# A change to a kernel

A Trainium2 kernel in Tile. Each change is traced through the code before it is run; then its result is given, and at the end why.

## The inputs

From the reference program:

~~~python
kernel_name = 'mk_gnn_preln_d1_gnn_r8_08bc4e'
_drawn_inputs = setup_inputs
def setup_inputs(seed: int=0):
    np.random.seed(seed)
    _w = jnp.asarray
    def _rec_inputs():
        import jax
        import jax.numpy as jnp
        _gk = jax.random.key(seed)
        x = -0.0003713 + 1 * jax.random.normal(jax.random.fold_in(_gk, 1), (12500, 128), jnp.float32)
        _s = jax.random.randint(jax.random.fold_in(_gk, 2), (200000,), 0, 12500, jnp.int32)
        _d = jax.random.randint(jax.random.fold_in(_gk, 3), (200000,), 0, 12500, jnp.int32)
        _loop = jnp.arange(12500, dtype=jnp.int32)
        src = jnp.concatenate([_s, _d, _loop])
        dst = jnp.concatenate([_d, _s, _loop])
        _o = jnp.argsort(dst, stable=True)
        src = src[_o]
        dst = dst[_o]
        edge_attr_48 = -4.21973e-05 + 0.999841 * jax.random.normal(jax.random.fold_in(_gk, 12), (412500, 48), jnp.float32)
        return (x, src, dst, edge_attr_48)
    x, src, dst, edge_attr_48 = _rec_inputs()
    def _L0_gnn_setup():
        import jax, jax.numpy as jnp
        import numpy as np
        N_NODES = 12500
        N_EDGES = 200000
        NODE_DIM = 128
        EDGE_DIM = 48
        GLOBAL_DIM = 64
        N_GRAPHS = 64
        HIDDEN = 256
        key = jax.random.key(seed)
        ks = jax.random.split(key, 9)
        nodes = jax.random.normal(ks[0], (N_NODES, NODE_DIM), dtype=jnp.float32)
        edges = jax.random.normal(ks[1], (N_EDGES, EDGE_DIM), dtype=jnp.float32)
        edge_index = jax.random.randint(ks[2], (2, N_EDGES), 0, N_NODES, dtype=jnp.int64)
        batch = jnp.sort(jax.random.randint(ks[3], (N_NODES,), 0, N_GRAPHS, dtype=jnp.int64))
        graph_globals = jax.random.normal(ks[4], (N_GRAPHS, GLOBAL_DIM), dtype=jnp.float32)
        in_dim = NODE_DIM + EDGE_DIM + GLOBAL_DIM
        s1 = 1.0 / np.sqrt(in_dim)
        s2 = 1.0 / np.sqrt(HIDDEN)
        W1 = jax.random.uniform(ks[5], (in_dim, HIDDEN), minval=-s1, maxval=s1, dtype=jnp.float32)
        b1 = jax.random.uniform(ks[6], (HIDDEN,), minval=-s1, maxval=s1, dtype=jnp.float32)
        W2 = jax.random.uniform(ks[7], (HIDDEN, NODE_DIM), minval=-s2, maxval=s2, dtype=jnp.float32)
        b2 = jax.random.uniform(ks[8], (NODE_DIM,), minval=-s2, maxval=s2, dtype=jnp.float32)
        return {'nodes': nodes, 'edges': edges, 'edge_index': edge_index, 'batch': batch, 'graph_globals': graph_globals, 'W1': W1, 'b1': b1, 'W2': W2, 'b2': b2}
    _L0_gnn_all = _L0_gnn_setup()
    _L0_gnn_in = {k: v for k, v in _L0_gnn_all.items() if k in ('graph_globals', 'W1', 'b1', 'W2', 'b2')}
    del _L0_gnn_all
    return {'x': x, 'src': src, 'dst': dst, 'edge_attr_48': edge_attr_48, 'L0_gnn_graph_globals': _L0_gnn_in['graph_globals'], 'L0_gnn_W1': _L0_gnn_in['W1'], 'L0_gnn_b1': _L0_gnn_in['b1'], 'L0_gnn_W2': _L0_gnn_in['W2'], 'L0_gnn_b2': _L0_gnn_in['b2']}
def setup_inputs(seed=0):
    import zlib
    import numpy as np
    out = dict(_drawn_inputs(seed))
    spreads = {}
    factors = {'L0_gnn_b1': 4.149}
    for name, (base, spread) in spreads.items():
        noise = np.random.default_rng([zlib.crc32(name.encode()), seed]).standard_normal(out[name].shape)
        drawn = base * np.exp(spread * noise) if base else spread * noise
        out[name] = jnp.asarray(drawn.astype(out[name].dtype))
    for name, factor in factors.items():
        out[name] = (out[name] * factor).astype(out[name].dtype)
    return out
~~~

## The kernel

This version passes the check below. Parts that the changes do not touch are left out, as marked.

~~~python
from contextlib import ExitStack
import concourse.bass as bass
import concourse.tile as tile
from concourse import mybir
from concourse.bass import ds
from concourse._compat import with_exitstack
F32 = mybir.dt.float32
I32 = mybir.dt.int32
AF = mybir.ActivationFunctionType
OP = mybir.AluOpType
AX = mybir.AxisListType
DVE = mybir.EngineType.DVE
LANDED = mybir.DependencyInfo(mybir.DependencyClass.Sync, mybir.DependencyReason.DATA)
PSUM = bass.MemoryType.PSUM
P = 128
EPS = 1e-5
@with_exitstack
def kernel_body(
# ... lines 19 to 21 left out
    dst: bass.AP,
    edge_attr: bass.AP,
    graph_globals: bass.AP,
    W1: bass.AP,
    b1: bass.AP,
    W2: bass.AP,
    b2: bass.AP,
    out: bass.AP,
):
    nc = tc.nc
    N, D = x.shape
    E, DE = edge_attr.shape
    G = graph_globals.shape[1]
    H = W1.shape[1]
# ... lines 36 to 64 stand in the diff
        return max(0, min(N - 1, centre(s) + SLACK))
    blocks = []
    n0 = 0
    if N % (4 * P):
        assert N % (4 * P) % 2 == 0 and N % (4 * P) <= 2 * P
        blocks.append((0, N % (4 * P) // 2, 2))
        n0 = N % (4 * P)
    while n0 < N:
        r = 4 if N - n0 > 4 * P else 2
        blocks.append((n0, P, r))
        n0 += r * P
    NBL = len(blocks)
    ready = [max(s for s in range(NS) if low(s) - BEFORE < a + m * r) for a, m, r in blocks]
    parts = [(0, 4 * CS)]
    while parts[-1][0] + parts[-1][1] < NCH:
        c0 = parts[-1][0] + parts[-1][1]
        parts.append((c0, min(P, NCH - c0)))
    const = ctx.enter_context(tc.tile_pool(name="const", bufs=1))
    rel = const.tile([P, NCH, T], F32)
    relt = const.tile([P, T], F32)
    aggT = const.tile([HI + DE, N + WG], F32)
    at_i = const.tile([1, NSP], I32)
    bad = const.tile([1, 1], I32)
    ident = const.tile([P, P], F32)
# ... lines 89 to 92 left out
    overp = const.tile([P, 1], F32)
    w1h = const.tile([D, H], F32)
    w1a = const.tile([P, H], F32)
    w1u = const.tile([G, H], F32)
    w2 = const.tile([P, NH, D], F32)
    b1_sb = const.tile([P, NH], F32)
    u = const.tile([G, 1], F32)
    b2_sb = const.tile([P, D], F32)
    bias = const.tile([P, NH], F32)
    def load_edges(e, c, n):
# ... lines 103 to 109 stand in the diff
        k = m - m % 16
# ... lines 111 to 117 stand in the diff
        mp = fast.enter_context(tc.tile_pool(name="mlp", bufs=2))
        ps_agg = fast.enter_context(tc.tile_pool(name="ps_agg", bufs=2, space=PSUM))
        ps_p = fast.enter_context(tc.tile_pool(name="ps_p", bufs=2, space=PSUM))
        ps_t = fast.enter_context(tc.tile_pool(name="ps_t", bufs=1, space=PSUM))
# ... lines 122 to 128 stand in the diff
        devc = one.tile([1, NSP], F32)
        pos = one.tile([P, NS, 2], F32)
        wcol = one.tile([P, 2], F32)
        wi = one.tile([P, 1], I32)
        perm = one.tile([P, CH, P // CH], F32)
        quarter = one.tile([P, CH], F32)
        same_c = one.tile([P, CH, W], F32)
        same_h = one.tile([P, P // CH], F32)
        NSB = 3
        sums = [one.tile([P, 2, P], F32, name=f"sums{i}") for i in range(NSB)]
        edges, onehots, places, banks_s, banks_p = ({} for _ in range(5))
        xs, scale, shift, xbs, ht, hids, pos_o, outs, banks, dsts = ({} for _ in range(10))
        def load_dst(i):
            c0, rows = parts[i]
            di = dp.tile([P, CE], I32, name="di")
            now = nc.sync.dma_start(di[:rows], dst[c0 * CE:(c0 + rows) * CE].rearrange("(c e) -> c e", e=CE))
            if i > 1:
                few(now)
            dsts[i] = di
# ... lines 148 to 194 stand in the diff
        def spread_dst(i, h):
            c0, rows = parts[i]
# ... lines 197 to 209 stand in the diff
            c0, rows = parts[i]
            outside(dsts[i][0][:rows], rows, CE, 4 * i)
            n, s0 = rows // CS, c0 // CS
            outside(pos[:, s0:s0 + n].rearrange("p s h -> p (s h)"), P, 2 * n, 4 * i + 2, overp)
        flight = []
        def few(now):
            if len(flight) == FLIGHT:
# ... lines 217 to 226 stand in the diff
                nc.vector.tensor_tensor(
                    oh[:k, a:b], iota[:k, None, :W].to_broadcast([k, b - a, W]),
                    r[:, :, None].to_broadcast([k, b - a, W]), OP.is_equal)
# ... lines 230 to 237 stand in the diff
            else:
# ... lines 239 to 262 stand in the diff
                                    pos[:, s, :, None].to_broadcast([P, 2, WP]), OP.is_equal)
            places[s] = po
# ... lines 265 to 282 stand in the diff
            xv = xt.rearrange("p r d -> p (r d)")[:, :r * D]
            for p0, p1 in by_rows(m):
                now = nc.sync.dma_start(xv[p0:p1], rows_of(x, a + p0 * r, p1 - p0, r))
            if j > 1:
                few(now)
            xs[j] = xt
        def stats(j):
            a, m, r = blocks[j]
            st = mp.tile([P, 4, 6], F32, name="st")
            mv = mp.tile([P, 4, 2], F32, name="mv", bufs=3)
# ... lines 293 to 297 left out
        def root(j):
            a, m, r = blocks[j]
            st, mv = scale[j]
            sc = mp.tile([P, 4], F32, name="sc4", bufs=3)
            nc.scalar.activation(sc[:m, :r], mv[:m, :r, 1], AF.Sqrt, bias=eps[:m])
            scale[j] = sc, mv
        def factors(j):
            a, m, r = blocks[j]
            sc, mv = scale[j]
            sh = mp.tile([P, 4], F32, name="sh4", bufs=3)
            nc.vector.reciprocal(sc[:m, :r], sc[:m, :r])
            nc.vector.scalar_tensor_tensor(sh[:m, :r], mv[:m, :r, 0], -1.0, sc[:m, :r], OP.mult, OP.mult)
            scale[j], shift[j] = sc, sh
        def plus_b2(j):
            a, m, r = blocks[j]
            xb = mp.tile([P, 4, D], F32, name="xb", bufs=4)
            nc.gpsimd.tensor_tensor(xb[:m, :r], xs[j][:m, :r], b2_sb[:m, None, :].to_broadcast([m, r, D]), OP.add)
            xbs[j] = xb
        def normal(j):
            a, m, r = blocks[j]
            xn = mp.tile([P, 4, D], F32, name="xn")
# ... lines 319 to 322 left out
        def turn(j):
            a, m, r = blocks[j]
            pt = ps_t.tile([P, 512], F32, name="pt")
            for q in range(r):
                nc.tensor.transpose(pt[:, q * m:(q + 1) * m], ht[j][:m, q], ident[:m, :m])
            ht[j] = pt
        def keep(j):
            a, m, r = blocks[j]
            hT = mp.tile([P, 4 * P], F32, name="hT")
            nc.scalar.copy(hT[:, :m * r].rearrange("d (p r) -> d r p", r=r),
                           ht[j][:, :m * r].rearrange("d (r p) -> d r p", r=r))
            ht[j] = hT
        def bank_is_shared(j):
            return blocks[j][1] * blocks[j][2] <= 256 and j < NBL - 1
        def bank(j, h):
# ... lines 338 to 344 stand in the diff
            n, small, ph = bank(j, h)
            nc.tensor.matmul(ph, w1h[:, h * P:(h + 1) * P], ht[j][:, :n], start=(h == 0 or not small),
                             stop=False, skip_group_check=True)
            hids[j, h] = ph
        def first_a(j):
            a, m, r = blocks[j]
            n = m * r
            for q in range(0, n, 256):
                w = min(256, n - q)
                for h in range(NH):
                    c = BEFORE + a + q
                    k = slice(0, DE) if bank_is_shared(j) else slice(HI * h, HI * h + DE)
                    nc.tensor.matmul(hids[j, h][:, q:q + w], w1a[k, h * P:(h + 1) * P], aggT[k, c:c + w],
                                     start=False, stop=True, skip_group_check=True)
        def relu(j):
            a, m, r = blocks[j]
            hids[j] = mp.tile([P, NH, 4, P], F32, name="hid")
            for h in range(NH):
                to, ph = hids[j][:, h, :r, :m], hids.pop((j, h)).rearrange("h (p r) -> h r p", r=r)
                if h and j >= NBL - 2:
                    nc.vector.tensor_scalar(to, ph, bias[:, h:h + 1], 0.0, OP.add, OP.max)
                else:
                    nc.scalar.activation(to, ph, AF.Relu, bias=bias[:, h:h + 1])
        def second(j, q0):
            a, m, r = blocks[j]
            if q0 == 0:
                pool, name = (ps_p, "pp") if j == NBL - 1 else (ps_o, "po")
                pos_o[j] = pool.tile([P, 512], F32, name=name).rearrange("p (r d) -> p r d", r=4)
            for q in range(q0, q0 + 2):
                for h in range(NH):
                    nc.tensor.matmul(pos_o[j][:m, q], hids[j][:, h, q, :m], w2[:, h], start=(h == 0), stop=(h == NH - 1))
        def result(j):
            a, m, r = blocks[j]
            ot = mp.tile([P, 4, D], F32, name="ot", bufs=3)
            nc.vector.tensor_tensor(ot[:m, :r], pos_o[j][:m, :r], xbs[j][:m, :r], OP.add)
            outs[j] = ot
        def store(j):
            a, m, r = blocks[j]
            ov = outs[j].rearrange("p r d -> p (r d)")[:, :r * D]
            queue = nc.gpsimd if j < NBL - 2 else nc.sync
            for p0, p1 in by_rows(m):
                queue.dma_start(rows_of(out, a + p0 * r, p1 - p0, r), ov[p0:p1])
        def load_weights():
            nc.gpsimd.dma_start(w1h, W1[0:D])
            nc.gpsimd.dma_start(w1a[0:DE], W1[D:D + DE])
            nc.gpsimd.dma_start(w1a[HI:K2], W1[D:D + DE])
            nc.gpsimd.dma_start(w1u, W1[D + DE:D + DE + G])
            with nc.allow_non_contiguous_dma(reason="a few hundred numbers, once"):
                nc.gpsimd.dma_start(b1_sb, b1.rearrange("(a p) -> p a", p=P))
                nc.gpsimd.dma_start(u, graph_globals[0:1].rearrange("a g -> g a"))
            nc.gpsimd.dma_start(w2, W2.rearrange("(a p) d -> p a d", p=P))
            nc.gpsimd.dma_start(b2_sb, b2[None, :].to_broadcast([P, D]))
        def bias_of_globals():
            pv = ps_o.tile([P, 512], F32, name="po")
            for h in range(NH):
                nc.tensor.matmul(pv[:, h:h + 1], w1u[:, h * P:(h + 1) * P], u, start=True, stop=True)
            nc.vector.tensor_tensor(bias, pv[:, :NH], b1_sb, OP.add)
        def deviation():
# ... lines 403 to 425 stand in the diff
        def verdict():
# ... lines 427 to 436 stand in the diff
            nc.vector.memset(perm, 0.0)
            nc.vector.memset(ones, 1.0)
            nc.gpsimd.affine_select(out=ident, in_=ident, compare_op=OP.not_equal, fill=1.0, base=0,
                                    pattern=[[-1, P]], channel_multiplier=1)
            nc.gpsimd.iota(iota, pattern=[[1, P]], base=0, channel_multiplier=0,
                           allow_small_or_imprecise_dtypes=True)
            nc.gpsimd.affine_select(out=perm, in_=perm, compare_op=OP.not_equal, fill=1.0, base=0,
                                    pattern=[[-1, CH], [-CH, P // CH]], channel_multiplier=1)
# ... lines 445 to 451 stand in the diff
                nc.gpsimd.memset(etail, 0.0)
                nc.gpsimd.memset(relt, -1.0)
            def zero(i):
                nc.gpsimd.memset(aggT[:, i * zw:min((i + 1) * zw, aggT.shape[1])], 0.0)
            zero(0)
            nc.vector.memset(eps, EPS)
            nc.vector.memset(over, float(1 - W))
            nc.vector.memset(overp, float(1 - WP))
            nc.vector.memset(chk, 0.0)
            warm = one.tile([P, 1], F32)
            nc.scalar.activation(warm, eps, AF.Sqrt, bias=eps)
            def spare():
                ph = ps_h.tile([P, 512], F32, name="ph")
                nc.tensor.matmul(ph, ones, iota[:, None, :].to_broadcast([P, 4, P]), start=True, stop=True)
# ... lines 466 to 470 left out
            nc.vector.tensor_reduce(quarter, perm, AX.X, OP.add)
            nc.vector.tensor_copy(same_c, quarter[:, :, None].to_broadcast([P, CH, W]))
            nc.vector.tensor_reduce(same_h, perm.rearrange("k c a -> k a c"), AX.X, OP.add)
            nc.vector.tensor_single_scalar(wi, wi, W - 1, OP.bitwise_and)
            nc.vector.tensor_scalar(wcol[:, 0:1], wi, float(SECOND), None, OP.add)
            nc.vector.tensor_copy(wcol[:, 1:2], wi)
            own_and_ref(0)
            for t in sums:
# ... lines 479 to 481 left out
            load_dst(1)
            load_x(0)
# ... lines 484 to 486 left out
            load(2, 1)
            load_x(1)
            for s in range(3, AHEAD):
                load(s, 0)
                load(s, 1)
            onehot(0)
            onehot(1)
            load_weights()
            todo = {}
            def at(k, f, *a):
# ... lines 497 to 520 stand in the diff
            for j in range(NW):
                r = blocks[j][2]
# ... lines 523 to 539 stand in the diff
                at(k - 4, factors, j)
                at(k - 4, plus_b2, j)
                at(k - 2, normal, j)
            at(where["a", 0] - 2, bias_of_globals)
            taken = {where["turn", j] for j in range(NBL)}
            def apart(k, f, *a):
                while k - 1 in taken or k in taken or k + 1 in taken:
                    k -= 1
                taken.add(k)
                at(k, f, *a)
                return k
            at(0, shift_dst, 1)
            at(2, spread_dst, 1, 0)
            at(2, spread_dst, 1, 1)
            at(2, middles, 0)
            at(4, own_and_ref, 1)
            at(6, middles, 1)
            at(10, check_dst, 0)
            at(12, check_dst, 1)
# ... lines 559 to 586 stand in the diff
                if s < LATE:
                    for p in now:
                        place(p)
                if s > 0 and s + AHEAD - 1 < NS:
                    load(s + AHEAD - 1, 0)
                    load(s + AHEAD - 1, 1)
                for f, a in todo.pop(2 * s, []):
                    f(*a)
                if s < LATE:
                    for p in now:
                        add(p)
                for f, a in todo.pop(2 * s + 1, []):
                    f(*a)
                if s >= LATE:
                    for p in now:
                        place(p)
                        add(p)
                aggregate(s, 0)
                aggregate(s, 1)
                keep_sums(s)
                if s == 1:
                    place_columns(0)
                if s > 0:
# ... lines 610 to 629 stand in the diff
    isbad = nc.values_load(bad[0:1, 0:1], min_val=0, max_val=1,
                           skip_runtime_bounds_check_because="clamped to 0..1 on the chip")
    with tc.If(isbad >= 1):
        WA = HI
        BA = 100
        assert N % BA == 0
        with tc.tile_pool(name="any", bufs=1) as ap, tc.tile_pool(
            name="ps_any", bufs=1, space=PSUM
        ) as pp:
            lo_row = ap.tile([1, NCH + 1], I32, name="lo_row")
            hi_row = ap.tile([1, NCH + 1], I32, name="hi_row")
            nc.gpsimd.memset(aggT, 0.0)
            def limits(df, rows, c0):
                sp = ap.tile([P, 2], F32, name="sp")
                nc.vector.tensor_reduce(sp[:rows, 0:1], df, AX.X, OP.min)
                nc.vector.tensor_reduce(sp[:rows, 1:2], df, AX.X, OP.max)
                nc.vector.tensor_scalar(sp[:rows], sp[:rows], 0.0, float(N - 1), OP.max, OP.min)
                for s, row in ((0, lo_row), (1, hi_row)):
                    pr = pp.tile([1, P], F32, name="pr")
                    nc.tensor.transpose(pr[:, :rows], sp[:rows, s:s + 1], ident[:rows, :rows])
                    nc.vector.tensor_copy(row[:, c0:c0 + rows], pr[:, :rows])
                return sp
            for c0 in range(0, NCH, P):
                rows = min(P, NCH - c0)
                di = ap.tile([P, CE], I32, name="di2")
                nc.sync.dma_start(di[:rows], dst[c0 * CE:(c0 + rows) * CE].rearrange("(c e) -> c e", e=CE))
                df = ap.tile([P, CE], F32, name="df2")
                nc.vector.tensor_copy(df[:rows], di[:rows])
                sp = limits(df[:rows], rows, c0)
                nc.vector.tensor_scalar(df[:rows], df[:rows], sp[:rows, 0:1], None, OP.subtract)
                dv = df.rearrange("c (p t) -> c t p", t=T)
                for t in range(T):
                    pt = pp.tile([P, P], F32, name="pt2")
                    nc.tensor.transpose(pt[:, :rows], dv[:rows, t, :], ident[:rows, :rows])
                    nc.scalar.copy(rel[:, c0:c0 + rows, t], pt[:, :rows])
            ta = NCH * CE
            d1 = ap.tile([1, TAIL], I32, name="d1")
            nc.sync.dma_start(d1, dst[None, ta:E])
            f1 = ap.tile([1, TAIL], F32, name="f1")
# ... lines 669 to 677 stand in the diff
                                         skip_runtime_bounds_check_because="clamped to 0..N-1 on the chip")
                          for row in (lo_row, hi_row)]
                r = ap.tile([P, T], F32, name="r")
                nc.vector.tensor_scalar(r[:k], r_view, float(WA), None, OP.add)
                with tc.For_i(lo, hi + 1, WA) as at:
                    at = nc.s_assert_within(at, 0, N - 1, skip_runtime_bounds_check_because="at most hi")
                    nc.vector.tensor_scalar(r[:k], r[:k], float(-WA), None, OP.add)
                    oh = ap.tile([P, T, WA], F32, name="oh2")
                    nc.vector.tensor_tensor(oh[:k], iota[:k, None, :WA].to_broadcast([k, T, WA]),
                                            r[:k, :, None].to_broadcast([k, T, WA]), OP.is_equal)
                    ps = pp.tile([DE, WA], F32, name="ps2")
                    for t in range(T):
                        nc.tensor.matmul(ps, e[:k, t * DE:(t + 1) * DE], oh[:k, t, :],
                                         start=(t == 0), stop=(t == T - 1))
                    to = aggT[:DE, ds(at + BEFORE, WA)]
                    nc.vector.tensor_tensor(to, to, ps, OP.add)
            with tc.For_i(0, NCH, 1) as c:
                e = ap.tile([P, T * DE], F32, name="e2")
# ... lines 696 to 701 stand in the diff
                xt = ap.tile([P, D], F32, name="xt2")
                nc.sync.dma_start(xt[:BA], x[ds(a, BA)])
                st = ap.tile([P, 6], F32, name="st2")
                mv = ap.tile([P, 2], F32, name="mv2")
                sc = ap.tile([P, 1], F32, name="sc2")
                sh = ap.tile([P, 1], F32, name="sh2")
                nc.vector.bn_stats(st[:BA], xt[:BA])
                nc.vector.bn_aggr(mv[:BA], st[:BA])
                nc.scalar.activation(sc[:BA], mv[:BA, 1:2], AF.Sqrt, bias=eps[:BA])
                nc.vector.reciprocal(sc[:BA], sc[:BA])
                nc.vector.scalar_tensor_tensor(sh[:BA], mv[:BA, 0:1], -1.0, sc[:BA], OP.mult, OP.mult)
                xn = ap.tile([P, D], F32, name="xn2")
                nc.scalar.activation(xn[:BA], xt[:BA], AF.Relu, bias=sh[:BA], scale=sc[:BA])
                pt = pp.tile([P, P], F32, name="pt2")
                nc.tensor.transpose(pt[:, :BA], xn[:BA], ident[:BA, :BA])
                hT = ap.tile([P, BA], F32, name="hT2")
                nc.scalar.copy(hT, pt[:, :BA])
                ag = ap.tile([P, BA], F32, name="ag2")
                nc.vector.tensor_copy(ag[:DE], aggT[:DE, ds(a + BEFORE, BA)])
                hid = ap.tile([P, NH, BA], F32, name="hid2")
                for h in range(NH):
                    ph = pp.tile([P, BA], F32, name="ph2")
                    nc.tensor.matmul(ph, w1h[:, h * P:(h + 1) * P], hT, start=True, stop=False)
                    nc.tensor.matmul(ph, w1a[:DE, h * P:(h + 1) * P], ag[:DE], start=False, stop=True)
                    nc.scalar.activation(hid[:, h], ph, AF.Relu, bias=bias[:, h:h + 1])
                po = pp.tile([P, D], F32, name="po2")
                for h in range(NH):
                    nc.tensor.matmul(po[:BA], hid[:, h], w2[:, h], start=(h == 0), stop=(h == NH - 1))
                ot = ap.tile([P, D], F32, name="ot2")
                nc.vector.tensor_tensor(ot[:BA], po[:BA], xt[:BA], OP.add)
                nc.vector.tensor_tensor(ot[:BA], ot[:BA], b2_sb[:BA], OP.add)
                nc.sync.dma_start(out[ds(a, BA)], ot[:BA])
_INS = ["x", "dst", "edge_attr_48", "L0_gnn_graph_globals", "L0_gnn_W1", "L0_gnn_b1", "L0_gnn_W2", "L0_gnn_b2"]
_OUTS = [((12500, 128), "float32")]
def kernel(**inputs):
# ... lines 737 to 743 left out
    for name in _INS:
        a = _np.ascontiguousarray(inputs[name])
        arrays[f"in_{name}_dram"] = a
        args.append(nc.dram_tensor(f"in_{name}_dram", a.shape, _mybir.dt.from_np(a.dtype), kind="ExternalInput").ap())
    for i, (shape, dtype) in enumerate(_OUTS):
        dt = _mybir.dt.from_np(_np.dtype(dtype))
        args.append(nc.dram_tensor(f"out_{i}_dram", shape, dt, kind="ExternalOutput").ap())
# ... lines 751 to 755 left out
~~~

## The check

Each version is built for the chip and then run in the instruction-level simulator with its race detector on. The run must end, and the outputs must be finite and agree with the reference within bounds. A version can fail by a data race, a semaphore race, a deadlock, NaN or inf, wrong values, a read of memory that it has not written, or a refusal by the build. The simulator fills memory that was never written with NaN and refuses most reads of bytes that still belong to an earlier tile. Tile gives a tile its slot at its first write; tiles of one tag take their slots in the order in which the code first writes them, while other ready work may be reordered; a deadlock over slots is found when the kernel is built.

## Change 1, to the kernel above

~~~diff
--- before.py
+++ after.py
@@ -36,29 +36,30 @@
     NH = H // P
     HI = 64
     K2 = HI + DE
-    T = 6
+    T = 7
     CE = P * T
     W = 32
     CH = P // W
     CS = 2 * CH
     ES = CS * CE
-    BEFORE, SECOND, WP = 118, 102, 116
+    BEFORE = SECOND = 118
+    WP = P
     WG = SECOND + WP
     NCH = E // CE
     NSF = NCH // CS
     TAIL = E - NCH * CE
     NS = NSF + 1
-    assert NCH == NSF * CS + 1 and TAIL % T == 0 and 0 < TAIL
-    TP = TAIL // T
-    PER = 11
+    assert NCH == NSF * CS + CH and 0 < TAIL
+    TT = next(t for t in range(1, T + 1) if TAIL % t == 0 and TAIL // t <= P)
+    TP = TAIL // TT
+    PER = 5
     SPAN = ES * N * PER // E
     EACH = -(-SPAN // PER)
     NSP = -(-NS // PER) * PER
-    HALF = (2 * CH + 1) * CE * N // (2 * E)
-    LAST = (2 * NCH - 1) * CE * N // (2 * E)
+    HALF = CH * CE * N // E
     SLACK = 47
     def centre(s):
-        return SPAN * (s // PER) + EACH * (s % PER) + HALF if s < NSF else LAST
+        return SPAN * (s // PER) + EACH * (s % PER) + HALF
     def low(s):
         return max(0, min(N - 1, centre(s) - SLACK))
     def high(s):
@@ -103,7 +104,7 @@
         return nc.sync.dma_start(
             e[:, :n], edge_attr[c * CE:(c + n) * CE].rearrange("(c p t) d -> p c (t d)", p=P, t=T))
     def load_tail(e):
-        nc.sync.dma_start(e[:TP], edge_attr[NCH * CE:E].rearrange("(p t) d -> p (t d)", t=T))
+        nc.sync.dma_start(e[:TP, :TT * DE], edge_attr[NCH * CE:E].rearrange("(p t) d -> p (t d)", t=TT))
     def rows_of(ap, a, m, r):
         return ap[a:a + m * r].rearrange("(p r) d -> p (r d)", r=r)
     def by_rows(m):
@@ -111,7 +112,7 @@
         return [(0, k)] + ([(k, m)] if k < m else [])
     fast = ExitStack()
     with fast:
-        ep = fast.enter_context(tc.tile_pool(name="edges", bufs=22))
+        ep = fast.enter_context(tc.tile_pool(name="edges", bufs=18))
         ohp = fast.enter_context(tc.tile_pool(name="oh", bufs=3))
         dp = fast.enter_context(tc.tile_pool(name="dst", bufs=2))
         xp = fast.enter_context(tc.tile_pool(name="x", bufs=5))
@@ -122,7 +123,7 @@
         ps_h = fast.enter_context(tc.tile_pool(name="ps_h", bufs=2, space=PSUM))
         ps_o = fast.enter_context(tc.tile_pool(name="ps_o", bufs=1, space=PSUM))
         one = fast.enter_context(tc.tile_pool(name="once", bufs=1))
-        NCK = 4 * len(parts) + 2
+        NCK = 4 * len(parts) + 4
         chk = one.tile([P, NCK + 1], F32)
         cen = one.tile([1, NSP], F32)
         dev = one.tile([1, NSP], F32)
@@ -148,47 +149,46 @@
         def shift_dst(i):
             c0, rows = parts[i]
             di = dsts[i]
-            sub = dp.tile([P, 1], F32, name="sub")
-            mid = dp.tile([P, 1], F32, name="mid")
-            nc.vector.tensor_scalar(sub[:rows], di[:rows, CE // 2:CE // 2 + 1], float(-W // 2), None, OP.add)
+            first = dp.tile([P, 1], F32, name="first")
+            nc.vector.tensor_copy(first[:rows], di[:rows, 0:1])
             df = dp.tile([P, CE], F32, name="df")
-            nc.vector.tensor_scalar(df[:rows], di[:rows], sub[:rows], None, OP.subtract)
-            nc.vector.tensor_scalar(mid[:rows], sub[:rows], float(W // 2), None, OP.add)
-            dsts[i] = df, mid
+            nc.vector.tensor_scalar(df[:rows], di[:rows], first[:rows], None, OP.subtract)
+            dsts[i] = df, first
         def own_and_ref(i):
             n, rows = parts[i][1] // CS, parts[i][1]
-            df, mid = dsts[i]
+            df, first = dsts[i]
+            m = rows // CH
             a = dp.tile([P, P // CH], F32, name="own")
-            nc.vector.tensor_scalar(a[:rows, :2 * n], same_h[:rows, :2 * n], mid[:rows], None, OP.mult)
+            nc.vector.tensor_scalar(a[:rows, :m], same_h[:rows, :m], first[:rows], None, OP.mult)
             b = dp.tile([P, P // CS, 2], F32, name="ref")
             nc.vector.tensor_scalar(
                 b[:rows, :n], perm[:rows, 0].rearrange("k (s h) -> k s h", h=2)[:, :n, 1:2].to_broadcast([rows, n, 2]),
-                mid[:rows], -1.0, OP.mult, OP.mult)
-            dsts[i] = df, mid, a, b
+                first[:rows], -1.0, OP.mult, OP.mult)
+            dsts[i] = df, first, a, b
         def middles(i):
             c0, rows = parts[i]
             n = rows // CS
             s0 = c0 // CS
-            _, mid, a, b = dsts[i]
+            _, first, a, b = dsts[i]
+            m = rows // CH
             pt = ps_t.tile([P, 512], F32, name="pt") if i else ps_o.tile([P, 512], F32, name="po")
-            nc.tensor.matmul(pt[:, :2 * n], same_c[:rows].rearrange("k c w -> k (c w)"), a[:rows, :2 * n],
+            nc.tensor.matmul(pt[:, :m], same_c[:rows].rearrange("k c w -> k (c w)"), a[:rows, :m],
                              start=True, stop=False, skip_group_check=True)
             nc.tensor.matmul(pt[:, :2 * n], ones[:rows], b[:rows, :n].rearrange("k s h -> k (s h)"),
                              start=False, stop=True, skip_group_check=True)
             row = P
-            nc.tensor.matmul(pt[0:1, row:row + n], mid[:rows],
+            nc.tensor.matmul(pt[0:1, row:row + n], first[:rows],
                              perm[:rows, 0].rearrange("k (s h) -> k s h", h=2)[:, :n, 1], start=False, stop=True,
                              skip_group_check=True)
-            m = n
-            if i == len(parts) - 1:
-                nc.tensor.matmul(pt[0:1, row + n:row + n + 1], mid[:rows], perm[:rows, 0, 2 * n:2 * n + 1],
-                                 start=False, stop=True, skip_group_check=True)
-                m = n + 1
             nc.vector.tensor_tensor(pos[:, s0:s0 + n], pt[:, :2 * n].rearrange("p (s h) -> p s h", h=2),
                                     wcol[:, None, :].to_broadcast([P, n, 2]), OP.add)
-            r = slice(s0, s0 + m)
+            if m > 2 * n:
+                nc.vector.tensor_tensor(pos[:, NSF, 0:1], pt[:, 2 * n:m], wcol[:, 0:1], OP.add)
+            put_at(slice(s0, s0 + n), pt[0:1, row:row + n])
+        def put_at(r, nodes):
+            m = r.stop - r.start
             mf = dp.tile([1, P], F32, name="mf")
-            nc.vector.tensor_tensor(dev[:, r], pt[0:1, row:row + m], cen[:, r], OP.subtract)
+            nc.vector.tensor_tensor(dev[:, r], nodes, cen[:, r], OP.subtract)
             nc.vector.tensor_scalar(devc[:, r], dev[:, r], float(-SLACK), float(SLACK), OP.max, OP.min)
             nc.vector.tensor_tensor(mf[:, :m], devc[:, r], cen[:, r], OP.add)
             nc.vector.tensor_scalar(at_i[:, r], mf[:, :m], 0.0, float(N - 1), OP.max, OP.min)
@@ -197,13 +197,14 @@
             dv = dsts[i][0].rearrange("c (p t) -> c t p", t=T)
             pool, name = ((ps_o, "po"), (ps_h, "ph"))[i] if h and i < 2 else (ps_t, "pt")
             pt = pool.tile([P, 512], F32, name=name)
-            for t in range(3):
-                nc.tensor.transpose(pt[:, t * rows:(t + 1) * rows], dv[:rows, 3 * h + t, :], ident[:rows, :rows])
+            t0, n = ((0, 4), (4, T - 4))[h]
+            for t in range(n):
+                nc.tensor.transpose(pt[:, t * rows:(t + 1) * rows], dv[:rows, t0 + t, :], ident[:rows, :rows])
             nc.scalar.copy(
-                rel[:, c0:c0 + rows, 3 * h:3 * h + 3].rearrange("p c t -> p t c"),
-                pt[:, :3 * rows].rearrange("p (t c) -> p t c", t=3))
+                rel[:, c0:c0 + rows, t0:t0 + n].rearrange("p c t -> p t c"),
+                pt[:, :n * rows].rearrange("p (t c) -> p t c", t=n))
         def outside(v, n, m, col, most=over):
-            sc = mp.tile([P, CE], F32, name="sc")
+            sc = mp.tile([P, CE], F32, name="sc", bufs=1)
             nc.scalar.activation(sc[:n, :m], v, AF.Relu, scale=-1.0, accum_out=chk[:n, col:col + 1])
             nc.scalar.activation(sc[:n, :m], v, AF.Relu, bias=most[:n], accum_out=chk[:n, col + 1:col + 2])
         def check_dst(i):
@@ -217,10 +218,13 @@
                 tc.add_manual_dep(now.ins, flight.pop(0).ins.name, LANDED, reason="few loads under way")
             flight.append(now)
         def load(s, h):
-            for c in range(CH * h, CH * (h + 1), 2) if s < NSF else range(2 * h, 2, 2):
+            if s == NSF and h:
+                edges[s].append(etail)
+                return
+            for c in range(CH * h, CH * (h + 1), 2):
                 e = ep.tile([P, 2, T * DE], F32, name="e")
-                few(load_edges(e, s * CS + c, 2 if s < NSF else 1))
-                edges.setdefault(s, []).extend([e[:, 0], e[:, 1] if s < NSF else etail])
+                few(load_edges(e, s * CS + c, 2))
+                edges.setdefault(s, []).extend([e[:, 0], e[:, 1]])
         def onehot(s):
             oh = ohp.tile([P, CS * T, W], F32, name="oh")
             def compare(k, a, b, r):
@@ -230,8 +234,8 @@
             def chunks(a, b):
                 compare(P, a * T, b * T, rel[:, s * CS + a:s * CS + b, :].rearrange("p c t -> p (c t)"))
             if s == NSF:
-                chunks(0, 1)
-                compare(P, T, 2 * T, relt)
+                chunks(0, CH)
+                compare(P, CH * T, CH * T + TT, relt[:, :TT])
             elif s < 2:
                 chunks(0, CH)
                 chunks(CH, CS)
@@ -239,24 +243,21 @@
                 chunks(0, CS)
             onehots[s] = oh
         def aggregate(s, h):
-            whole = s < NSF
+            left = s == NSF and h
             if h == 0:
                 banks_s[s] = ps_agg.tile([P, 512], F32, name="ps")[:, :2 * DE].rearrange("p (h f) -> p h f", h=2)
-                if not whole:
-                    return
             ps, es, oh = banks_s[s], edges[s], onehots[s]
-            for t in range(T):
-                for q in range(CH) if whole else range(2):
-                    c = CH * h + q if whole else q
+            for t in range(TT if left else T):
+                for q in range(1 if left else CH):
+                    c = CH * h + q
                     nc.tensor.matmul(
                         ps[W * q:W * (q + 1), h], oh[:, c * T + t], es[c][:, t * DE:(t + 1) * DE],
-                        start=(t == 0 and (h == 0 or not whole)), stop=(t == T - 1), skip_group_check=True)
+                        start=(t == 0 and h == 0), stop=(t == (TT if left else T) - 1), skip_group_check=True)
         def keep_sums(s):
-            h = slice(0, 2) if s < NSF else slice(1, 2)
-            k = P if s < NSF else 2 * W
-            to = sums[s % NSB].rearrange("p h (u f) -> p h u f", u=2)[:k, h, :, :DE]
             ps = banks_s.pop(s)
-            nc.scalar.copy(to, ps[:k, h, None, :].to_broadcast([k, h.stop - h.start, 2, DE]))
+            for k, h in ((P, slice(0, 2)),) if s < NSF else ((P, slice(0, 1)), (W, slice(1, 2))):
+                to = sums[s % NSB].rearrange("p h (u f) -> p h u f", u=2)[:k, h, :, :DE]
+                nc.scalar.copy(to, ps[:k, h, None, :].to_broadcast([k, h.stop - h.start, 2, DE]))
         def place_columns(s):
             po = ohp.tile([P, 2, WP], F32, name="place")
             nc.vector.tensor_tensor(po, iota[:, None, :WP].to_broadcast([P, 2, WP]),
@@ -265,18 +266,16 @@
         def place(s):
             banks_p[s] = pp = ps_p.tile([P, 512], F32, name="pp")
             po = places.pop(s)
-            whole = s < NSF
-            k = P if whole else 2 * W
-            for h in range(2) if whole else (1,):
+            for h in range(2):
+                k = W if s == NSF and h else P
                 nc.tensor.matmul(pp[:HI + DE, SECOND * h:SECOND * h + WP], sums[s % NSB][:k, h, :HI + DE], po[:k, h],
-                                 start=(h == 0 or not whole), stop=(h == 1), skip_group_check=True)
+                                 start=(h == 0), stop=(h == 1), skip_group_check=True)
         def add(s):
             _, v = nc.values_load_multi_w_load_instructions(
                 at_i[0:1, s:s + 1], engines=[DVE], min_val=low(s), max_val=high(s),
                 skip_runtime_bounds_check_because="clamped to these on the chip")
-            a = 0 if s < NSF else SECOND
-            to = aggT[:, ds(v[0] + a, WG - a)]
-            nc.vector.tensor_tensor(to, to, banks_p.pop(s)[:HI + DE, a:WG], OP.add)
+            to = aggT[:, ds(v[0], WG)]
+            nc.vector.tensor_tensor(to, to, banks_p.pop(s)[:HI + DE, :WG], OP.add)
         def load_x(j):
             a, m, r = blocks[j]
             xt = xp.tile([P, 4, D], F32, name="xt")
@@ -338,7 +337,7 @@
             n = blocks[j][1] * blocks[j][2]
             small = bank_is_shared(j)
             if h == 0 or not small:
-                pool, name = (ps_t, "pt") if j == NBL - 2 else (ps_h, "ph")
+                pool, name = (ps_agg, "ps") if j == NBL - 2 else (ps_h, "ph")
                 banks[j] = pool.tile([P, 512], F32, name=name)
             return n, small, banks[j][:, 256 * h * small:256 * h * small + n]
         def first_h(j, h):
@@ -403,23 +402,24 @@
             nc.vector.tensor_tensor(dev[:, :NS], dev[:, :NS], devc[:, :NS], OP.subtract)
             nc.vector.tensor_tensor(devc[:, :NS], dev[:, :NS], dev[:, :NS], OP.mult)
             nc.vector.tensor_reduce(chk[0:1, NCK:NCK + 1], devc[:, :NS], AX.X, OP.max)
-        tail_di = one.tile([P, T], I32)
+        tail_di = one.tile([P, TT], I32)
         tail_md = one.tile([P, 1], I32)
         etail = one.tile([P, T * DE], F32)
         def load_tail_dst():
             ta = NCH * CE
-            at = ta - CE // 2
             load_tail(etail)
-            with nc.allow_non_contiguous_dma(reason="84 numbers, once"):
-                nc.sync.dma_start(tail_di[:TP], dst[ta:E].rearrange("(p t) -> p t", t=T))
-                nc.sync.dma_start(tail_md[:TP], dst[None, at:at + 1].to_broadcast([TP, 1]))
+            with nc.allow_non_contiguous_dma(reason="some hundred numbers, once"):
+                nc.sync.dma_start(tail_di[:TP], dst[ta:E].rearrange("(p t) -> p t", t=TT))
+                nc.sync.dma_start(tail_md, dst[None, ta:ta + 1].to_broadcast([P, 1]))
         def tail_dst():
-            sub = one.tile([P, 1], F32)
-            nc.vector.tensor_scalar(sub[:TP], tail_md[:TP], float(-W // 4), None, OP.add)
-            nc.vector.tensor_scalar(relt[:TP], tail_di[:TP], sub[:TP], None, OP.subtract)
-            outside(relt[:TP], TP, T, 4 * len(parts))
-            nc.vector.tensor_copy(pos[:, NSF], wcol[:, 1:2].to_broadcast([P, 2]))
-            nc.vector.tensor_scalar(pos[W:2 * W, NSF], pos[W:2 * W, NSF], float(W // 4), None, OP.add)
+            first = one.tile([P, 1], F32)
+            nc.vector.tensor_copy(first, tail_md)
+            nc.vector.tensor_scalar(relt[:TP, :TT], tail_di[:TP], first[:TP], None, OP.subtract)
+            outside(relt[:TP, :TT], TP, TT, 4 * len(parts))
+            nc.vector.tensor_scalar(pos[:, NSF, 0:1], pos[:, NSF, 0:1], first, None, OP.subtract)
+            nc.vector.tensor_copy(pos[:, NSF, 1:2], wcol[:, 1:2])
+            outside(pos[:, NSF], P, 2, 4 * len(parts) + 2, overp)
+            put_at(slice(NSF, NS), first[0:1])
         worst = one.tile([P, 1], F32)
         def worst_of_all():
             nc.vector.tensor_reduce(worst, chk, AX.X, OP.max)
@@ -427,10 +427,10 @@
             pv = ps_t.tile([P, 512], F32, name="pt")
             nc.tensor.matmul(pv[0:1, :1], worst, ones[:, 0:1], start=True, stop=True)
             nc.vector.tensor_scalar(bad, pv[0:1, :1], 0.0, 1.0, OP.max, OP.min)
-        AHEAD = 5
+        AHEAD = 4
         EARLY = 2
         FLIGHT = 5
-        LATE = NS - 8
+        LATE = NS - 7
         with tc.manual_schedule():
             load_dst(0)
             nc.vector.memset(ident, 0.0)
@@ -445,7 +445,6 @@
             nc.gpsimd.iota(wi, pattern=[[0, 1]], base=0, channel_multiplier=1)
             nc.gpsimd.iota(cen, pattern=[[SPAN, NSP // PER], [EACH, PER]], base=HALF, channel_multiplier=0,
                            allow_small_or_imprecise_dtypes=True)
-            nc.gpsimd.memset(cen[:, NSF:NS], float(LAST))
             ZN = 16
             zw = -(-aggT.shape[1] // ZN)
             def clear_tail():
@@ -497,24 +496,26 @@
                 todo.setdefault(max(0, k), []).append((f, a))
             def placed(s):
                 return min(s + 2, max(LATE, s + 1))
-            SHARE, LAST_SHARE = 1.05, 1.3
+            SHARE, LAST_SHARE = 1.25, 1.5
             NW = NBL - 2
             where, room = {}, {}
             def piece(name, j, k, us, *fs):
                 k = max(k, piece.last)
-                while room.setdefault(k, (SHARE if k < 2 * NS - 28 else LAST_SHARE) + min(0.5, room.get(k - 1, 0.0))) < us / 2:
+                while room.setdefault(k, (SHARE if k < 2 * NS - 24 else LAST_SHARE) + min(0.5, room.get(k - 1, 0.0))) < us / 2:
                     k += 1
                 room[k] -= us
                 piece.last = where[name, j] = k
                 for f, a in fs:
                     at(k, f, *a)
             piece.last = 0
+            def behind(name, j):
+                return where[name, j] // 2 * 2 + 2
             def turned(j):
                 k = 8 + 3 * j if j < 2 else 2 * placed(ready[j]) - 2
                 piece("turn", j, k, 0.16 * blocks[j][2], (turn, (j,)), (keep, (j,)))
             def hidden_x(j):
                 us = 0.22 * blocks[j][2]
-                piece("h0", j, where["turn", j] + 2, us, (first_h, (j, 0)))
+                piece("h0", j, behind("turn", j), us, (first_h, (j, 0)))
                 piece("h1", j, where["h0", j], us, (first_h, (j, 1)))
             turned(0)
             hidden_x(0)
@@ -523,17 +524,19 @@
                 piece("a", j, 2 * placed(ready[j]) + (4 if j == 0 else 2), 0.27 * r, (first_a, (j,)), (relu, (j,)))
                 if j + 1 < NW:
                     turned(j + 1)
-                for q in range(0, r, 2):
-                    piece("o", j, where["a", j] + 2, 0.9, (second, (j, q)))
+                for q in range(0, r, 2) if j + 1 < NW else ():
+                    piece("o", j, behind("a", j), 0.9, (second, (j, q)))
                 if j + 1 < NW:
                     hidden_x(j + 1)
-                at(where["o", j] + 1, result, j)
-                at(where["o", j] + 1, store, j)
-            where["turn", NBL - 2], where["turn", NBL - 1] = where["turn", NW - 1] + 2, where["turn", NW - 1] + 4
+                    at(where["o", j] + 1, result, j)
+                    at(where["o", j] + 1, store, j)
+            for j in (NBL - 2, NBL - 1):
+                where["turn", j] = behind("turn", j - 1)
+            assert where["a", NW - 1] < 2 * NS and where["turn", NBL - 1] < 2 * NS
             for j in range(NBL):
                 k = where["turn", j]
                 if j > 1:
-                    at(k - 20, load_x, j)
+                    at(k - 17, load_x, j)
                 near = j < 2
                 at(k - (6 if near else 8), stats, j)
                 at(k - (4 if near else 6), root, j)
@@ -559,28 +562,26 @@
             for k in range(1, 10, 2):
                 at(k, spare)
             for i in range(2, len(parts)):
-                need = 2 * (parts[i][0] // CS)
+                need = 2 * (parts[i][0] // CS - (4 if i == len(parts) - 1 else 0))
                 k = apart(need - 4, middles, i)
                 at(k + 2, check_dst, i)
                 k = apart(k - 1, spread_dst, i, 1)
                 k = apart(k - 1, spread_dst, i, 0)
                 at(k - 2, own_and_ref, i)
                 at(k - 4, shift_dst, i)
-                at(k - 16, load_dst, i)
-            at(2 * (NS - 44), clear_tail)
-            at(2 * (NS - 40), load_tail_dst)
-            at(2 * (NS - 20), tail_dst)
-            at(2 * (NS - 10), deviation)
-            at(2 * (NS - 9), worst_of_all)
-            apart(2 * (NS - 7), verdict)
+                at(k - 14, load_dst, i)
+            at(2 * (NS - 38), clear_tail)
+            at(2 * (NS - 34), load_tail_dst)
+            k = apart(2 * (NS - 6), verdict)
+            at(k - 2, worst_of_all)
+            at(k - 4, deviation)
+            at(k - 6, tail_dst)
             for i in range(1, ZN):
                 at(2 * (min(s for s in range(NS) if high(s) + WG > i * zw) - 2), zero, i)
             x1, x2 = NBL - 2, NBL - 1
             for j in (x1, x2):
                 at(where["turn", j], turn, j)
                 at(where["turn", j], keep, j)
-            for h in range(NH):
-                at(where["turn", x2] + 2, first_h, x1, h)
             assert placed(ready[x1]) < NS
             for s in range(NS):
                 now = [p for p in range(NS) if placed(p) == s]
@@ -610,20 +611,26 @@
                     place_columns(s)
                 if s + EARLY < NS:
                     onehot(s + EARLY)
+            first_h(x1, 0)
+            first_h(x1, 1)
             first_h(x2, 0)
             first_h(x2, 1)
+            place(NS - 1)
+            add(NS - 1)
             for k in sorted(todo):
                 for f, a in todo.pop(k):
                     f(*a)
+            second(NW - 1, 0)
             first_a(x1)
             relu(x1)
-            place(NS - 1)
-            add(NS - 1)
+            first_a(x2)
+            relu(x2)
+            second(NW - 1, 2)
+            result(NW - 1)
+            store(NW - 1)
             second(x1, 0)
             result(x1)
             store(x1)
-            first_a(x2)
-            relu(x2)
             second(x2, 0)
             result(x2)
             store(x2)
@@ -669,9 +676,10 @@
             nc.vector.tensor_copy(f1, d1)
             sp = limits(f1, 1, NCH)
             nc.vector.tensor_scalar(f1, f1, sp[0:1, 0:1], None, OP.subtract)
-            for t in range(T):
+            nc.vector.memset(relt, -1.0)
+            for t in range(TT):
                 pt = pp.tile([P, P], F32, name="pt2")
-                nc.tensor.transpose(pt[:TP, :1], f1.rearrange("c (p t) -> c t p", t=T)[:, t, :], ident[:1, :1])
+                nc.tensor.transpose(pt[:TP, :1], f1.rearrange("c (p t) -> c t p", t=TT)[:, t, :], ident[:1, :1])
                 nc.scalar.copy(relt[:TP, t:t + 1], pt[:TP, :1])
             def windows(e, r_view, c, k):
                 lo, hi = [nc.values_load(row[0:1, c], min_val=0, max_val=N - 1,
@@ -696,6 +704,7 @@
                 nc.sync.dma_start(e, edge_attr[ds(c * CE, CE)].rearrange("(p t) d -> p (t d)", t=T))
                 windows(e, rel[:, ds(c, 1), :].rearrange("p c t -> p (c t)"), ds(c, 1), P)
             e = ap.tile([P, T * DE], F32, name="e3")
+            nc.vector.memset(e, 0.0)
             load_tail(e)
             windows(e, relt[:TP], slice(NCH, NCH + 1), TP)
             with tc.For_i(0, N, BA) as a:
~~~

### Trace

1. Hunks in order.
   - Constants: `T = 7`, `BEFORE = SECOND = 118`, `WP = P`, `TT`, `PER = 5`, new asserts, no `LAST`.
   - `load_tail`: now `TT` edges per partition.
   - Pools: `edges` goes from 22 to 18 slots; `NCK` is `4 * len(parts) + 4`.
   - `shift_dst`, `own_and_ref`, `middles`, `put_at`: offsets come from each chunk's first node; `pos[:, NSF, 0:1]` is written here.
   - `spread_dst` splits 4+3; `sc` gets one slot.
   - `load`, `onehot`, `aggregate`, `keep_sums`, `place`, `add`: the last step holds four chunks and the tail.
   - `bank`: block NBL-2 moves from tag `pt` to `ps`.
   - Tail loading and `tail_dst` are rewritten; `AHEAD = 4`, `LATE = NS - 7`.
   - `cen` memset goes; piece budgets, timings and the end order change.
   - Fallback: `relt` and `e3` are memset; the tail uses `TT`.

2. Constants. CE = 896, NCH = 460, NSF = 57, NS = 58; 460 = 57*8+4 satisfies the assert. TAIL = 340, so TT = 4 and TP = 85. SPAN = 1086, EACH = 218, HALF = 108, NSP = 60. centre(57) = 11946+436+108 = 12490; the true first node of the tail is about 412160/33 = 12489.7. The iota gives `cen[57]` the same value, so the removed memset is not missed.

3. Window arithmetic. WG = 246, so `aggT` has 12746 columns. `add` reaches at most 12499+246 = 12745, in bounds. Column SECOND is the reference node. The second half places at 118..245, the first at 0..127; both fit a bank. `start=(h == 0)` clears the bits, columns 118..127 add, and 128..245 overwrite. All 246 columns that `add` reads are written.

4. Does the data stay inside the windows? A chunk spans about 27 nodes of W = 32. The first chunk starts about 109 nodes before the reference, leaving about 9; the last first-half chunk ends near 118-27+31 = 122 of 127. Deviations are about one or two nodes. An excess is caught by `outside` and taken by the fallback branch.

5. `middles`, parts (0,32), (32,128), (160,128), (288,128), (416,44). For the last, n = 5 and m = 11. The first matmul writes columns 0..10, the second subtracts the reference in 0..9, and the third writes 128..132 where the bits are clear. Column 10 plus `wcol[:, 0:1]` goes to `pos[:, 57, 0:1]`; `tail_dst` subtracts the tail's first node. Column 1 becomes `wcol[:, 1:2]`, which is right for the 32 rows used.

6. Could `tail_dst` precede that write? `middles(4)` starts from 96-4 = 92 and only moves earlier. `verdict` starts from 104. The turns fall near 94, 98, 102 and 106, so `apart` leaves it near 104 or 100. `tail_dst` is then at 94 or later, `deviation` at k-4 follows it, and `place_columns(57)` comes at s = 57.

7. Last step. `load(57, 0)` gives four entries from chunks 456..459; `load(57, 1)` appends `etail`. `aggregate` uses one-hot columns 0..27, then 28..31, which `compare(P, CH * T, CH * T + TT, relt[:, :TT])` writes. Rows 85..127 of `relt` are -1 and `etail` is zeroed before loading. The h=1 matmuls write quadrant 0 only, with bits cleared by h=0; `keep_sums` reads `W` rows there and `place` uses k = W. Nothing unwritten is read.

8. `spread_dst`: four transposes of 128 columns fill exactly 512 fp32, one bank. `chk` has 25 columns; the tail uses 20..23 and `NCK` = 24 is the deviation.

9. SBUF, in bytes, padded to 32, taking the omitted const tiles as iota, ones, eps and over. const 70560; edges 18*2688 = 48384; oh 24576; dst 15936; x 10240; mlp 34784 (hid 8192, xb 8192, ot 6144, xn and hT 4096 each, sc 3584, small 480); once about 7200. Total about 211680, against 224-16 KiB = 212992, the SBUF accounting in the Trainium skill. Narrow, but about 500 above the old total and inside.

10. Rotating tiles. Edges: steps s..s+3 need 16 of 18. `xt`: load 25 near k=97 follows `normal(20)` near 96, so five suffice. `xb`: 22..25 are live at 110, exactly four. `hT(25)` at 114 takes block 23's slot, after `first_h(23)` near 113. The pieces sum to about 5.3 per 4.7 half-steps against budget 1.25, so no backlog grows; `a` for 23 lands at 114, below 116, and the asserts hold.

11. PSUM. After the loop `first_h(x1, 0)` takes tag `ps`, whose older slot (s = 56) `keep_sums(56)` has freed. `first_h(x2, ·)` takes both `ph` slots, freed by `relu(23)`. `po` goes 22, 23, 24, each after the previous `result`; x2 uses `pp` after `add(57)`. `first_a(x2)` follows that add.

12. `hid` has two slots. hid(23) and hid(24) hold them when `relu(x2)` first writes hid(25), yet `second(NW - 1, 2)`, the last reader of hid(23), is written after it. Is that a cycle? `relu(x2)` waits on ScalarE and VectorE. On TensorE, after `first_a(x2)`, `second(23, 2)` needs only hid(23) and the `po` tile already held; neither needs `relu(x2)`. `relu(x2)` waiting on the other engines does not hold TensorE, so these matmuls can be taken and the slot freed. `result(23)` on VectorE is not needed for the release. It would fail only if `tc.manual_schedule()` forced one total order across engines, which the printed lines do not show.

13. Fallback: `nc.vector.memset(relt, -1.0)` and `nc.vector.memset(e, 0.0)` cover columns TT..T-1, so its extra products are zero.

14. Weighing. The arithmetic, masks, PSUM bits and bounds close. The riskiest new access is the write of hid(25) before the written last read of hid(23); `second(NW - 1, 2)`, runnable on TensorE without it, closes it. SBUF space is the second concern. The forecast is a pass, with a slot deadlock at the build as the main alternative.

Verdict before the run: it passes the check (chance of passing: 64 in 100).

### Result

The version passed the check. It also gave the right result on a Trainium2 chip.

## Why change 1 passed

A near version read memory that it had not written, or went out of bounds:

~~~text
RuntimeError: Attempt to read data for sbuf tensor worst_127 (id: 42) accessed memory that's uninitialized
~~~

From that version to this one:

~~~diff
--- before.py
+++ after.py
@@ -573,8 +573,8 @@
             at(2 * (NS - 38), clear_tail)
             at(2 * (NS - 34), load_tail_dst)
-            at(2 * (NS - 10), tail_dst)
-            at(2 * (NS - 8), deviation)
-            at(2 * (NS - 7), worst_of_all)
-            apart(2 * (NS - 5), verdict)
+            k = apart(2 * (NS - 6), verdict)
+            at(k - 2, worst_of_all)
+            at(k - 4, deviation)
+            at(k - 6, tail_dst)
             for i in range(1, ZN):
                 at(2 * (min(s for s in range(NS) if high(s) + WG > i * zw) - 2), zero, i)
~~~

The easiest break is the order of `worst_of_all` and `verdict`. `apart` moves a stage to an earlier key while a neighbouring key is in `taken`, but plain `at` keeps its key.

Replaying `piece` puts the turn of block 20 at 98, of 21 at 103 (102 has no room left) and of 22 at 106.

In the near version `apart(2 * (NS - 5), verdict)` starts at 106. Keys 106 to 102 each touch 103 or 106, so it lands at 101. `worst_of_all` stays at 2 * (58 - 7) = 102. The matmul over `worst` in `verdict` is therefore written before `nc.vector.tensor_reduce(worst, chk, AX.X, OP.max)`. That matches the message, which names `worst_127` as uninitialized; the message does not name the reader, which is likely that matmul.

This version starts at 104 and also lands at 101, but `at(k - 2, worst_of_all)` gives 99, `deviation` 97 and `tail_dst` 95. `middles` of the last part starts at 92 and can only move earlier, so `tail_dst` still follows it.

The rule comes from the code: writing order follows the `todo` keys, so a producer must be written before the point where `apart` put its consumer. The message confirms it.

The trace in hindsight. The pass was forecast, but the deciding pair was not examined. Step 6 came closest: it ordered `middles`, `tail_dst` and `deviation`, and never put `worst_of_all` before `verdict`.

Its positions were a guess. "the turns fall near 94, 98, 102 and 106": block 21's turn is at 103. "`apart` leaves it near 104 or 100": 104 touches 103, so it is 101, which puts `tail_dst` at 95.

Step 9 partly rests on left-out const tiles; the build settles that space suffices. Step 12 rested on unseen ordering under `tc.manual_schedule()`; the build found no slot deadlock. The other recounted numbers hold.

To carry over. When a scheduling helper may move a consumer to an earlier slot, replay where it lands and check that every producer comes before that landing point, whether it is keyed from that point or from a fixed number.
